# Layer-0 edge weighting and target/weight slot copies moved from the vector engine to the scalar engine, with shared scratch memory and re-based group counters

A Trainium2 kernel in raw Bass, reviewed for correctness before it was run.

## The reference

~~~python
import numpy as np
import jax
import jax.numpy as jnp
def _softmax(x, axis=-1):
    return jax.nn.softmax(x, axis=axis)
def _gelu(x):
    return jax.nn.gelu(x, approximate=True)
def _silu(x):
    return jax.nn.silu(x)
def _sigmoid(x):
    return jax.nn.sigmoid(x)
def _layernorm(x, axis=-1, eps=1e-05):
    m = jnp.mean(x, axis=axis, keepdims=True)
    v = jnp.var(x, axis=axis, keepdims=True)
    return (x - m) / jnp.sqrt(v + eps)
def _scatter_add(tgt, idx, src, axis=0):
    return tgt.at[idx].add(src)
def _segment_sum(src, seg, n):
    return jax.ops.segment_sum(src, seg, n)
kernel_name = 'mk_gnn_preln_d2_gnn_r8_0fe3b5'
def setup_inputs(seed: int=0):
    np.random.seed(seed)
    _w = jnp.asarray
    def _rec_inputs():
        import jax
        import jax.numpy as jnp
        _gk = jax.random.key(seed)
        x = -0.0005121 + 1.001 * jax.random.normal(jax.random.fold_in(_gk, 1), (6250, 64), jnp.float32)
        src = jax.random.randint(jax.random.fold_in(_gk, 2), (200000,), 0, 6250, jnp.int32)
        dst = jnp.minimum((6250 * jax.random.uniform(jax.random.fold_in(_gk, 3), (200000,)) ** 2.0).astype(jnp.int32), 49999)
        _o = jnp.argsort(dst, stable=True)
        src = src[_o]
        dst = dst[_o]
        edge_attr_64 = -2.25437e-05 + 0.999858 * jax.random.normal(jax.random.fold_in(_gk, 12), (200000, 64), jnp.float32)
        edge_weight = jax.random.uniform(jax.random.fold_in(_gk, 13), (200000,), jnp.float32, 0.0, 1)
        return (x, src, dst, edge_attr_64, edge_weight)
    x, src, dst, edge_attr_64, edge_weight = _rec_inputs()
    def _L0_gnn_setup():
        import jax, jax.numpy as jnp
        import numpy as np
        N_NODES = 6250
        N_EDGES = 100000
        D_IN = 64
        D_OUT = 64
        key = jax.random.key(seed)
        k_x, k_src, k_dst, k_w, k_b = jax.random.split(key, 5)
        x = jax.random.normal(k_x, (N_NODES, D_IN), dtype=jnp.float32)
        edge_src = jax.random.randint(k_src, (N_EDGES,), 0, N_NODES, dtype=jnp.int64)
        edge_dst = jax.random.randint(k_dst, (N_EDGES,), 0, N_NODES, dtype=jnp.int64)
        edge_w = jnp.ones((N_EDGES,), dtype=jnp.float32)
        W = jax.random.normal(k_w, (D_IN, D_OUT), dtype=jnp.float32) * (1.0 / np.sqrt(D_IN))
        b = jax.random.normal(k_b, (D_OUT,), dtype=jnp.float32) * 0.01
        return {'x': x, 'edge_src': edge_src, 'edge_dst': edge_dst, 'edge_w': edge_w, 'W': W, 'b': b}
    _L0_gnn_all = _L0_gnn_setup()
    _L0_gnn_in = {k: v for k, v in _L0_gnn_all.items() if k in ('W', 'b')}
    del _L0_gnn_all
    def _L1_gnn_setup():
        import jax, jax.numpy as jnp
        import numpy as np
        N_NODES = 12500
        N_EDGES = 125000
        D_NODE = 64
        D_EDGE = 64
        key = jax.random.key(seed)
        ks = jax.random.split(key, 8)
        node_features = jax.random.normal(ks[0], (N_NODES, D_NODE), dtype=jnp.float32)
        edge_features = jax.random.normal(ks[1], (N_EDGES, D_EDGE), dtype=jnp.float32)
        src = jax.random.randint(ks[2], (N_EDGES,), 0, N_NODES)
        tgt = jax.random.randint(ks[3], (N_EDGES,), 0, N_NODES)
        fan_msg = D_NODE + D_EDGE
        W_msg = jax.random.uniform(ks[4], (fan_msg, D_NODE), dtype=jnp.float32, minval=-1.0 / np.sqrt(fan_msg), maxval=1.0 / np.sqrt(fan_msg))
        b_msg = jnp.zeros((D_NODE,), dtype=jnp.float32)
        W_upd = jax.random.uniform(ks[5], (D_NODE, D_NODE), dtype=jnp.float32, minval=-1.0 / np.sqrt(D_NODE), maxval=1.0 / np.sqrt(D_NODE))
        b_upd = jnp.zeros((D_NODE,), dtype=jnp.float32)
        eps = jnp.zeros((1,), dtype=jnp.float32)
        return {'node_features': node_features, 'edge_features': edge_features, 'W_msg': W_msg, 'b_msg': b_msg, 'W_upd': W_upd, 'b_upd': b_upd, 'eps': eps, 'src': src, 'tgt': tgt}
    _L1_gnn_all = _L1_gnn_setup()
    _L1_gnn_in = {k: v for k, v in _L1_gnn_all.items() if k in ('W_msg', 'b_msg', 'W_upd', 'b_upd', 'eps')}
    del _L1_gnn_all
    return {'x': x, 'src': src, 'dst': dst, 'edge_attr_64': edge_attr_64, 'edge_weight': edge_weight, 'L0_gnn_W': _L0_gnn_in['W'], 'L0_gnn_b': _L0_gnn_in['b'], 'L1_gnn_W_msg': _L1_gnn_in['W_msg'], 'L1_gnn_b_msg': _L1_gnn_in['b_msg'], 'L1_gnn_W_upd': _L1_gnn_in['W_upd'], 'L1_gnn_b_upd': _L1_gnn_in['b_upd'], 'L1_gnn_eps': _L1_gnn_in['eps']}
def reference(x, src, dst, edge_attr_64, edge_weight, L0_gnn_W, L0_gnn_b, L1_gnn_W_msg, L1_gnn_b_msg, L1_gnn_W_upd, L1_gnn_b_upd, L1_gnn_eps):
    import jax
    import jax.numpy as jnp
    def _L0_gnn_ref(x, edge_src, edge_dst, edge_w, W, b):
        import jax, jax.numpy as jnp
        import numpy as np
        N_NODES = 6250
        N_EDGES = 100000
        D_IN = 64
        D_OUT = 64
        h = x @ W + b
        msgs = edge_w[:, None] * h[edge_src]
        agg = jax.ops.segment_sum(msgs, edge_dst, num_segments=N_NODES)
        deg = jax.ops.segment_sum(edge_w, edge_dst, num_segments=N_NODES)
        agg = agg / (deg[:, None] + 1e-06)
        return jax.nn.relu(agg)
    def _L1_gnn_ref(node_features, edge_features, W_msg, b_msg, W_upd, b_upd, eps, src, tgt):
        import jax, jax.numpy as jnp
        import numpy as np
        N_NODES = 12500
        N_EDGES = 125000
        D_NODE = 64
        D_EDGE = 64
        src_feats = node_features[src]
        msg_in = jnp.concatenate([src_feats, edge_features], axis=-1)
        messages = jax.nn.gelu(msg_in @ W_msg + b_msg)
        agg = jax.ops.segment_sum(messages, tgt, num_segments=node_features.shape[0])
        h = (1.0 + eps) * node_features + agg
        out = jax.nn.gelu(h @ W_upd + b_upd)
        return out
    h = jnp.maximum(_layernorm(x, axis=-1), 0.0)
    x = x + _L0_gnn_ref(h, src, dst, edge_weight, L0_gnn_W, L0_gnn_b)
    h = jnp.maximum(_layernorm(x, axis=-1), 0.0)
    x = x + _L1_gnn_ref(h, edge_attr_64, L1_gnn_W_msg, L1_gnn_b_msg, L1_gnn_W_upd, L1_gnn_b_upd, L1_gnn_eps, src, dst)
    return x
_drawn_inputs = setup_inputs
def setup_inputs(seed=0):
    import zlib
    import numpy as np
    out = dict(_drawn_inputs(seed))
    spreads = {'L1_gnn_b_msg': (0.0, 0.1), 'L1_gnn_b_upd': (0.0, 0.382)}
    factors = {'edge_weight': 3.58, 'L0_gnn_b': 8.0}
    for name, (base, spread) in spreads.items():
        noise = np.random.default_rng([zlib.crc32(name.encode()), seed]).standard_normal(out[name].shape)
        drawn = base * np.exp(spread * noise) if base else spread * noise
        out[name] = jnp.asarray(drawn.astype(out[name].dtype))
    for name, factor in factors.items():
        out[name] = (out[name] * factor).astype(out[name].dtype)
    return out
~~~

## The kernel before

This version passed the check below.

Parts that the change does not touch are left out, as marked.

~~~python
import concourse.bass as bass
from concourse import mybir
from contextlib import ExitStack
def two_layer_gnn(
    nc: bass.Bass,
    x: bass.AP,
    src: bass.AP,
    dst: bass.AP,
    edge_attr: bass.AP,
    edge_weight: bass.AP,
    W0: bass.AP,
    b0: bass.AP,
    W_msg: bass.AP,
    b_msg: bass.AP,
    W_upd: bass.AP,
    b_upd: bass.AP,
    eps: bass.AP,
    out: bass.AP,
):
    fp32 = mybir.dt.float32
    i32 = mybir.dt.int32
    u16 = mybir.dt.uint16
# ... lines 23 to 25 left out
    ALU = mybir.AluOpType
    ACT = mybir.ActivationFunctionType
    AX = mybir.AxisListType
    N, D = x.shape
    E = src.shape[0]
    P = 128
    PN = 125
    KN = 5
    CHUNK = PN * KN
    NC = N // CHUNK
    assert NC * CHUNK == N
    J = 8
    G = P * J
    SLOTS = 4
    NG = -(-E // G)
    NG = -(-NG // SLOTS) * SLOTS
    BODIES = NG // SLOTS
    LAST = NG - 1
    assert (NG - 1) * G < E <= NG * G
    TWICE = NG * G - E
    assert TWICE % J == 0
    WIN = 128
    MAXW = -(-N // WIN)
    DA = D + 1
    HALF = (P, NG - P)
    LN_EPS = 1e-5
    DEG_EPS = 1e-6
    NK = NC * KN
    JG = J - 1
    EXTRA = 2
    JP = [[JG - (layer == 0 and s == EXTRA) for s in range(SLOTS)] for layer in range(2)]
    SPLIT = 3
    PAIRS = NG // 2
    PE2 = 2 * P
    PE3 = 3 * P
    h0_table = nc.dram_tensor("h0_table", (N, D), fp32, kind="Internal").ap()
    p1_table = nc.dram_tensor("p1_table", (N, D), fp32, kind="Internal").ap()
    last_src = nc.dram_tensor("last_src", (2, NG, P), u16, kind="Internal").ap()
# ... lines 64 to 67 left out
    UC = 2
    UNITS = NC // UC
    UN = UC * KN
    UQ = UN // 2
    UD = UN * D
    BANK = 512
    assert UC * UNITS == NC and UQ == 5
    CONSTS = 7
    ctx = ExitStack()
    with ctx:
        def sb(name, shape, dt=fp32):
            return ctx.enter_context(nc.sbuf_tensor(name, shape, dt))
        def sem(name):
            return ctx.enter_context(nc.semaphore(name))
# ... lines 82 to 106 left out
        src_last = sb("src_last", [P, 2, 2, P], u16)
        src_tab = sb("src_tab", [P, NG * J], u16)
        dw_tab = sb("dw_tab", [P, NG, 2, J])
        stat = sb("stat", [P, 2, 4])
        stat_i = sb("stat_i", [P, 2, 1], i32)
        row_f = sb("row_f", [1, 3, NG])
        minus_row = sb("minus_row", [1, NG])
        row_i = sb("row_i", [1, NG, 4], i32)
        base_bc = sb("base_bc", [P, NG])
        x_sb = sb("x_sb", [PN, NC, KN * D])
        h_sb = sb("h_sb", [PN, NC, KN * D])
        sq = sb("sq", [PN, 2, UC, KN * D])
        ln_m = sb("ln_m", [PN, 6, NK])
        deg = sb("deg", [PN, 2, UC, KN])
        sums_sb = sb("sums_sb", [DA, N + WIN])
        hT = sb("hT", [P, 2, UQ * PN])
        idx = sb("idx", [P, SLOTS, J], i32)
        rows = sb("rows", [P, SLOTS, J, DA])
        ea = sb("ea", [P, SLOTS, J * D])
        eT = sb("eT", [P, J // 2 * P])
        pre = sb("pre", [P, 2, J * D])
        msg = sb("msg", [P, 2, J * D])
        dw = sb("dw", [P, 2, 2, J])
        onehot = sb("onehot", [P, 2, J, WIN])
        tick = sb("tick", [1, SLOTS])
        ps = ctx.enter_context(nc.psum_tensor("ps", [P, 8, 512], fp32))
        psW = [ps[:, 0, 0:WIN], ps[:, 7, 0:WIN]]
        psT = ps[:, 1, :]
        psM = ps[:, 2, :]
        psR = [ps[:, 3:5, :], ps[:, 5:7, :]]
        psU = [ps[:, 1 + 2 * i:3 + 2 * i, :] for i in range(2)]
        psN = [ps[:, 1 + i, :] for i in range(2)]
        psH = ps[:, 5:7, :]
        psP = [ps[:, 0, :], ps[:, 7, :]]
        psS = ps[:, 7, :]
        psG = [ps[:, 3 + i, 0:SPLIT * D] for i in range(2)]
        psX = ps[:, 5, 0:SPLIT * D]
        s_w = sem("weights_loaded")
# ... lines 145 to 155 left out
        s_srct = sem("src_table_part")
        s_dwt = sem("target_weight_table_part")
        s_stats = sem("group_stats_ready")
        s_stat_t = sem("group_stats_transposed")
# ... lines 160 to 226 left out
        def _(sp):
# ... lines 228 to 233 left out
            def load_edges(to, a, loaded):
                sp.dma_start(to[:, 0, :], a[0:P * G].rearrange("(r e) -> r e", e=G)).then_inc(loaded, 16)
                sp.dma_start(to[0:HALF[1] - 1, 1, :],
                             a[P * G:LAST * G].rearrange("(r e) -> r e", e=G)).then_inc(loaded, 16)
                sp.dma_start(to[HALF[1] - 1:HALF[1], 1, :],
                             a[E - G:E].rearrange("(r e) -> r e", e=G)).then_inc(loaded, 16)
# ... lines 240 to 260 left out
            sp.dma_start(W0_sb[0:D, 0:D], W0).then_inc(s_w, 16)
            sp.dma_start(W0_sb[D:DA, 0:D], b0.rearrange("(a n) -> a n", a=1)).then_inc(s_w, 16)
            sp.dma_start(bm_bc[:, :], b_msg.rearrange("(a n) -> a n", a=1).to_broadcast([PN, D])).then_inc(s_w, 16)
            for h in range(2):
                sp.dma_start(W1a_sb[h * D:(h + 1) * D, h * D:(h + 1) * D], W_msg[0:D, :]).then_inc(s_w, 16)
                sp.dma_start(W1b_sb[h * D:(h + 1) * D, h * D:(h + 1) * D], W_msg[D:2 * D, :]).then_inc(s_w, 16)
            sp.dma_start(Wu_sb[0:D, :], W_upd).then_inc(s_w, 16)
            sp.dma_start(Wu_sb[D:DA, :], b_upd.rearrange("(a n) -> a n", a=1)).then_inc(s_w, 16)
            sp.dma_start(eps_sb[:, :], eps.rearrange("(a n) -> a n", a=1).to_broadcast([P, 1])).then_inc(s_w, 16)
            def load_ea(g, s):
# ... lines 271 to 298 left out
            for s in range(SLOTS):
                sp.wait_ge(s_et, (BODIES - 2) * SLOTS + s + 1)
                load_ea((BODIES - 1) * SLOTS + s, s)
                if s == 0:
# ... lines 303 to 308 left out
        def _(pool):
            nc.gpsimd.memset(ident[:, :], 0.0).then_inc(s_identf, 1)
            pool.wait_ge(s_identf, 1)
            nc.gpsimd.affine_select(out=ident[:, :], in_=ident[:, :], compare_op=ALU.not_equal, fill=1.0,
                                    base=0, pattern=[[-1, P]], channel_multiplier=1).then_inc(s_const, 1)
            nc.gpsimd.iota(iota_i[:, :], pattern=[[1, WIN]], base=0, channel_multiplier=0).then_inc(s_const, 1)
            nc.gpsimd.memset(rows[:, :, :, D:DA], 1.0).then_inc(s_const, 1)
            nc.gpsimd.iota(node_i[:, :], pattern=[[1, 1]], base=0,
                           channel_multiplier=KN).then_inc(s_const, 1)
            nc.gpsimd.memset(sums_sb[:, :], 0.0).then_inc(s_zero, 1)
# ... lines 319 to 324 left out
            for layer, table in ((0, h0_table), (1, p1_table)):
                if layer == 1:
                    pool.wait_ge(s_agg, UNITS)
                    nc.gpsimd.memset(sums_sb[D:DA, :], 1.0).then_inc(s_ones, 1)
                pool.wait_ge(s_tabw[layer], UNITS * 16)
                with pool.Fori(layer * BODIES + 1, (layer + 1) * BODIES + 1) as turn:
                    for s in range(SLOTS):
                        pool.wait_ge(s_const, CONSTS)
                        pool.wait_ge(s_idx[s], turn)
                        pool.wait_ge(s_used[s], turn)
                        for j in range(JP[layer][s]):
                            nc.gpsimd.indirect_dma_start(
                                out=rows[:, s, j, 0:D], out_offset=None, in_=table[:, :],
                                in_offset=bass.IndirectOffsetOnAxis(ap=idx[:, s, j:j + 1].bitcast(u32), axis=0),
                            ).then_inc(s_gat[s], 16)
        @block.scalar
        def _(act):
            def copy_idx(g, s):
                nc.scalar.copy(idx[:, s, :], src_tab[:, bass.ds(g * J, J)]).then_inc(s_idx[s], 1)
            def square(layer, u):
                act.wait_ge(s_sub[layer], u + 1)
                if u >= 2:
                    act.wait_ge(s_var[layer], u - 1)
                nc.scalar.activation(sq[:, u % 2, :, :], unit(h_sb, u), ACT.Square).then_inc(s_sq[layer], 1)
            def root(layer, u):
                at = slice(u * UN, (u + 1) * UN)
                act.wait_ge(s_var[layer], u + 1)
                nc.scalar.activation(ln_m[:, 3, at], ln_m[:, 2, at], ACT.Sqrt).then_inc(s_std[layer], 1)
            def high(layer, u):
                nc.scalar.copy(split_to(u)[:, :, 0:D], rows3(unit(h_sb, u))).then_inc(s_hi[layer], 1)
            def middle(layer, u):
                act.wait_ge(s_rest[layer], u + 1)
                nc.scalar.copy(split_to(u)[:, :, D:2 * D], rows3(sq[:, u % 2, :, :])).then_inc(s_mid[layer], 1)
            def take(first, to, done):
                for half in range(2):
                    r = HALF[half]
                    act.wait_ge(s_tr, first + half + 1)
                    for m in range(2):
                        last = nc.scalar.copy(
                            to[:, 4 * m:4 * m + 4, half * P:half * P + r],
                            psR[half][:, m, :].rearrange("p (j g) -> p j g", g=P)[:, :, 0:r])
                    last.then_inc(done, 1)
            for u in range(UNITS + 1):
                if u < UNITS:
                    square(0, u)
                if u:
                    root(0, u - 1)
            act.wait_ge(s_src, 48)
            nc.scalar.copy(src_last[:, 0, :, :], src_raw[:, 0, :].rearrange("r (p j) -> r j p", j=J)[:, JG - 1:J, :])
            nc.scalar.copy(src_last[0:HALF[1], 1, :, :],
                           src_raw[0:HALF[1], 1, :].rearrange("r (p j) -> r j p", j=J)[:, JG - 1:J, :]).then_inc(s_last, 1)
            take(0, src_tab[:, :].rearrange("p (g j) -> p j g", j=J), s_srct)
            act.wait_ge(s_srct, 2)
            for s in range(SLOTS):
                copy_idx(s, s)
            act.wait_ge(s_h[0], UNITS)
            for u in range(UNITS):
                high(0, u)
            take(2, dw_tab[:, :, 0, :].rearrange("p g j -> p j g"), s_dwt)
            for u in range(UNITS):
                middle(0, u)
            take(4, dw_tab[:, :, 1, :].rearrange("p g j -> p j g"), s_dwt)
            with act.Fori(0, BODIES - 1) as b:
                for s in range(SLOTS):
                    act.wait_ge(s_gat[s], (b + 1) * (16 * JP[0][s]))
                    copy_idx((b + 1) * SLOTS + s, s)
            for s in range(SLOTS):
                act.wait_ge(s_gat[s], BODIES * 16 * JP[0][s])
                copy_idx(s, s)
            act.wait_ge(s_scale, 1)
            for u in range(UNITS + 2):
                if u >= 2:
                    v = u - 2
                    act.wait_ge(s_ht, v + 1)
                    if v >= 2:
                        act.wait_ge(s_tab, v - 1)
                        act.wait_ge(s_seed[0], v - 1)
                    nc.scalar.copy(hT[:, v % 2, 0:4 * PN], psH[:, 0, 0:4 * PN])
                    nc.scalar.copy(hT[:, v % 2, 4 * PN:5 * PN], psH[:, 1, 0:PN]).then_inc(s_htc, 1)
                if u < UNITS:
                    square(1, u)
                if 1 <= u <= UNITS:
                    root(1, u - 1)
                if u >= 2:
                    act.wait_ge(s_htc, v + 1)
                    for q in range(UQ):
                        last = nc.scalar.activation(nodes_of(v * UN + 2 * q + 1), hT[D:P, v % 2, q * PN:(q + 1) * PN],
                                                    ACT.Copy, scale=scale1[D:P, 0:1])
                    last.then_inc(s_seed[1], 1)
            act.wait_ge(s_picked[0], NG)
            for u in range(UNITS):
                act.wait_ge(s_tabc, u + 1)
                high(1, u)
                if u:
                    middle(1, u - 1)
            middle(1, UNITS - 1)
            def message(b, s):
                act.wait_ge(s_et, b * SLOTS + (s + 1))
                nc.scalar.copy(eT[:, :], psT[:, :]).then_inc(s_etc, 1)
                act.wait_ge(s_used[s], b + (1 + BODIES + 1))
                act.wait_ge(s_done, b * SLOTS + (s + 1))
                nc.scalar.activation(msg[:, s % 2, :], pre[:, s % 2, :], ACT.Gelu_apprx_tanh).then_inc(s_msg, 1)
            with act.Fori(0, BODIES - 1) as b:
                for s in range(SLOTS):
                    message(b, s)
                    copy_idx((b + 1) * SLOTS + s, s)
            for s in range(SLOTS):
                message(BODIES - 1, s)
            for c in range(NC):
                act.wait_ge(s_fin_mm, c + 1)
                nc.scalar.activation(h_sb[:, c, :], psN[c % 2][0:PN, 0:KN * D], ACT.Gelu_apprx_tanh).then_inc(s_fin_g, 1)
        @block.tensor
        def _(pe):
            pe.wait_ge(s_const, CONSTS)
            def turn(a, half, to):
                r = HALF[half]
                v = a[0:r, half, :].rearrange("r (p j) -> r j p", j=J)
                for j in range(J):
                    last = nc.tensor.transpose(to[:, j // 4, (j % 4) * P:(j % 4) * P + r],
                                               v[:, j, :], ident[0:r, 0:r])
                last.then_inc(s_tr, 1)
            pe.wait_ge(s_srcf, 1)
            turn(src_f, 0, psR[0])
            turn(src_f, 1, psR[1])
# ... lines 449 to 460 left out
            pe.wait_ge(s_rowf, 1)
            nc.tensor.matmul(psS[:, 0:NG], ones_row[:, :], row_f[:, 0, :],
                             start=True, stop=True).then_inc(s_base_ps, 1)
            pe.wait_ge(s_wt, 48)
            for half in range(2):
                pe.wait_ge(s_dwt, half + 1)
                turn(w_raw, half, psR[half])
            def gather(layer, b, s, shift):
                g = b * SLOTS + (s + shift)
                pair = 2 * b + (s + shift) // 2
                at = (s + shift) % 2 * P
                pe.wait_ge(s_pick[layer], pair + 1)
                if shift:
                    pe.wait_ge(s_prow[layer], g)
                for n in range(NK):
                    last = nc.tensor.matmul(psG[(s + shift) % 2], pick[(s + shift) // 2 % 2][0:PN, n, at:at + P],
                                            parts[:, n, :], start=(n == 0), stop=(n == NK - 1))
                last.then_inc(s_picked[layer], 1)
            def extra(q):
# ... lines 480 to 482 left out
                return last
            def next_extra(b, s, last_body):
                if s == 0:
                    extra(2)
                elif s == 1:
                    extra(3).then_inc(s_xpicked, 1)
                elif s == 2 and not last_body:
                    pe.wait_ge(s_half, b + 1)
                    pe.wait_ge(s_xrow, b + 1)
                    extra(0)
                elif s == 3 and not last_body:
                    extra(1).then_inc(s_xused, 1)
            def windows(layer, b, s, lhs, width):
                g = b * SLOTS + s
                pe.wait_ge(s_oh[layer], b * SLOTS + (s + 1))
                pe.wait_ge(s_acc[layer], b * SLOTS + (s + 1))
                def product(done):
                    for j in range(J):
                        last = nc.tensor.matmul(psW[s % 2][0:width, :], lhs(j), onehot[:, s % 2, j, :],
                                                start=(j == 0), stop=(j == J - 1))
                    last.then_inc(done[layer], 1)
                product(s_win)
                count = pe.value_load(row_i[0:1, bass.ds(g, 1), 1], min_val=1, max_val=MAXW)
                with pe.If(count > 1):
                    before = pe.value_load(row_i[0:1, bass.ds(g, 1), 2], min_val=0, max_val=MAXW * NG)
                    with pe.Fori(0, count - 1) as i:
                        pe.wait_ge(s_more_oh[layer], before + i + 1)
                        product(s_more_win)
            pe.wait_ge(s_parts[0], UNITS)
            pe.wait_ge(s_dwt, 4)
            gather(0, 0, 0, 0)
            extra(0)
            extra(1).then_inc(s_xused, 1)
            pe.wait_ge(s_tables, 1)
            def first(b, last_body):
                for s in range(SLOTS):
                    if not (last_body and s == SLOTS - 1):
                        gather(0, b, s, 1)
                    next_extra(b, s, last_body)
                    pe.wait_ge(s_gat[s], (b + 1) * (16 * JP[0][s]))
                    pe.wait_ge(s_prow[0], b * SLOTS + (s + 2))
                    if s == EXTRA:
                        pe.wait_ge(s_xrow, b + 1)
                    windows(0, b, s, lambda j, s=s: rows[:, s, j, :], DA)
            with pe.Fori(0, BODIES - 1) as b:
                first(b, False)
            first(BODIES - 1, True)
            for s in range(SLOTS):
                pe.wait_ge(s_used[s], BODIES + 1)
            pe.wait_ge(s_acc[0], NG + 2)
            pe.wait_ge(s_w, 16 * 10)
            def sums_product(sums, c, W, width, to):
                v = sums[:, c * CHUNK:(c + 1) * CHUNK].rearrange("f (p k) -> f k p", k=KN)
                for k in range(KN):
                    last = nc.tensor.matmul(to[0:PN, k * width:(k + 1) * width], v[:, k, :], W,
                                            start=True, stop=True)
                return last
            for u in range(UNITS + 2):
                if u < UNITS:
                    if u >= 2:
                        pe.wait_ge(s_x1, u - 1)
                    for i in range(UC):
                        last = sums_product(sums_sb, u * UC + i, W0_sb[:, :], DA, psU[u % 2][:, i, :])
                    last.then_inc(s_agg, 1)
                if u >= 2:
# ... lines 548 to 551 left out
                    flat = unit(h_sb, v).rearrange("p c e -> p (c e)")
                    for q in range(UQ):
                        last = nc.tensor.transpose(psH[:, q // 4, q % 4 * PN:(q % 4 + 1) * PN],
                                                   flat[:, q * P:(q + 1) * P], ident[0:PN, 0:PN])
                    last.then_inc(s_ht, 1)
                    pe.wait_ge(s_htc, v + 1)
                    if v:
                        pe.wait_ge(s_tabc, v)
                    for q in range(UQ):
                        last = nc.tensor.matmul(psP[q // 4][0:PN, q % 4 * P:(q % 4 + 1) * P],
                                                hT[:, v % 2, q * PN:(q + 1) * PN], W1a_sb[:, :],
                                                start=True, stop=True)
                    last.then_inc(s_tab, 1)
            def edge_transpose(b, s, shift):
                slot = (s + shift) % SLOTS
                g = b * SLOTS + (s + shift)
                pe.wait_ge(s_ea[slot], (b + (s + shift) // SLOTS + 1) * 16)
                if shift:
                    pe.wait_ge(s_etc, g)
                for q in range(J // 2):
                    last = nc.tensor.transpose(psT[:, q * P:(q + 1) * P], ea[:, slot, q * P:(q + 1) * P],
                                               ident[:, :])
                last.then_inc(s_et, 1)
            def edge_product(b, s, shift):
                g = b * SLOTS + (s + shift)
                pe.wait_ge(s_etc, g + 1)
                if shift:
                    pe.wait_ge(s_used[s], b + (1 + BODIES + 1))
                for q in range(J // 2):
                    last = nc.tensor.matmul(psM[:, q * P:(q + 1) * P], eT[:, q * P:(q + 1) * P],
                                            W1b_sb[:, :], start=True, stop=True)
                last.then_inc(s_em, 1)
            pe.wait_ge(s_tabc, UNITS)
            edge_transpose(0, 0, 0)
            pe.wait_ge(s_parts[1], UNITS)
            gather(1, 0, 0, 0)
            edge_product(0, 0, 0)
            def second(b, last_body):
                for s in range(SLOTS):
                    if not (last_body and s == SLOTS - 1):
                        edge_transpose(b, s, 1)
                        gather(1, b, s, 1)
                        edge_product(b, s, 1)
                    pe.wait_ge(s_msg, b * SLOTS + (s + 1 + 2))
                    windows(1, b, s, lambda j, s=s: msg[:, s % 2, j * D:(j + 1) * D], D)
            with pe.Fori(0, BODIES - 1) as b:
                second(b, False)
            second(BODIES - 1, True)
            pe.wait_ge(s_done, NG + 2)
            pe.wait_ge(s_ones, 1)
            pe.wait_ge(s_acc[1], NG + 2)
            for c in range(NC):
                if c >= 2:
                    pe.wait_ge(s_fin_g, c - 1)
                sums_product(sums_sb, c, Wu_sb[:, :], D, psN[c % 2]).then_inc(s_fin_mm, 1)
        @block.vector
        def _(dve):
            at = [0, 0]
            def meta(ins):
                at[0] += 1
                ins.then_inc(s_dvm, 1)
                dve.wait_ge(s_dvm, at[0])
            def step(ins):
                at[1] += 1
# ... lines 616 to 619 left out
            step(nc.vector.memset(W0_sb[:, :], 0.0))
            nc.vector.memset(W0_sb[D:DA, D:DA], 1.0)
            nc.vector.memset(ones_row[:, :], 1.0).then_inc(s_const, 1)
            def m(q, u):
# ... lines 624 to 631 left out
            def variance(layer, u):
                dve.wait_ge(s_sq[layer], u + 1)
                step(nc.vector.tensor_reduce(m(4, u), rows3(sq[:, u % 2, :, :]), AX.X, ALU.add))
                nc.vector.tensor_scalar(m(2, u), m(4, u), 1.0 / D, LN_EPS,
                                        ALU.mult, ALU.add).then_inc(s_var[layer], 1)
            def normed(layer, u):
                dve.wait_ge(s_std[layer], u + 1)
                step(nc.vector.reciprocal(m(5, u), m(3, u)))
                nc.vector.scalar_tensor_tensor(out=rows3(unit(h_sb, u)), in0=rows3(unit(h_sb, u)), scalar=0.0,
                                               in1=mb(5, u), op0=ALU.max, op1=ALU.mult).then_inc(s_h[layer], 1)
            def rest(layer, u):
                dve.wait_ge(s_hi[layer], u + 1)
# ... lines 644 to 664 left out
            for half in range(2):
                r = HALF[half]
                nc.vector.tensor_reduce(stat[0:r, half, 0:1], dst_f[0:r, half, :], AX.X, ALU.min)
                meta(nc.vector.tensor_reduce(stat[0:r, half, 1:2], dst_f[0:r, half, :], AX.X, ALU.max))
                meta(nc.vector.tensor_tensor(stat[0:r, half, 2:3], stat[0:r, half, 1:2], stat[0:r, half, 0:1],
                                             ALU.subtract))
                meta(nc.vector.tensor_copy(stat_i[0:r, half, :], stat[0:r, half, 2:3]))
                meta(nc.vector.tensor_scalar(stat_i[0:r, half, :], stat_i[0:r, half, :], 7, None,
                                             ALU.logical_shift_right))
                last = nc.vector.tensor_scalar_add(stat[0:r, half, 3:4], stat_i[0:r, half, :], 1.0)
            last.then_inc(s_stats, 1)
            dve.wait_ge(s_stat_t, 1)
            meta(nc.vector.tensor_copy(row_f[:, 0:2, :],
                                       psS[0:1, :].rearrange("a (q g) -> a q g", q=2)[:, :, 0:NG]))
            nc.vector.tensor_tensor_scan(row_f[:, 2, :], row_f[:, 1, :], minus_row[:, :], 0.0,
                                         ALU.add, ALU.add).then_inc(s_rowf, 1)
            dve.wait_ge(s_rowf, 1)
            meta(nc.vector.scalar_tensor_tensor(out=row_f[:, 2, :], in0=row_f[:, 2, :], scalar=1.0,
                                                in1=row_f[:, 1, :], op0=ALU.add, op1=ALU.subtract))
            meta(nc.vector.tensor_copy(row_i[:, :, 0:3].rearrange("a g q -> a q g"), row_f[:, :, :]))
            rest(0, 0)
            rest(0, 1)
            dve.wait_ge(s_base_ps, 1)
            meta(nc.vector.tensor_copy(base_bc[:, :], psS[:, 0:NG]))
            dve.wait_ge(s_dwt, 2)
            meta(nc.vector.tensor_tensor(dw_tab[:, :, 0, :], dw_tab[:, :, 0, :],
                                         base_bc[:, :].unsqueeze(2).to_broadcast([P, NG, J]), ALU.subtract))
            meta(nc.vector.memset(dw_tab[0:TWICE // J, LAST, 0, :], -1e6))
            def onehots(layer, par, done):
                for j in range(J):
                    if layer == 0:
                        last = nc.vector.tensor_scalar(onehot[:, par, j, :], iota[:, :], dw[:, par, 0, j:j + 1],
                                                       dw[:, par, 1, j:j + 1], ALU.is_equal, ALU.mult)
                    else:
                        last = nc.vector.tensor_scalar(onehot[:, par, j, :], iota[:, :], dw[:, par, 0, j:j + 1],
                                                       None, ALU.is_equal)
                last.then_inc(done, 1)
            def first_onehots(layer, b, s, shift):
                g = b * SLOTS + (s + shift)
                par = (s + shift) % 2
                nc.vector.tensor_copy(dw[:, par, :, :], dw_tab[:, bass.ds(g, 1), :, :].rearrange(
                    "p a q j -> p (a q) j")).then_inc(s_dw[layer], 1)
                dve.wait_ge(s_dw[layer], b * SLOTS + (s + shift + 1))
                onehots(layer, par, s_oh[layer])
            def width(layer, i):
                return PE3 if layer == 0 and i == 0 else PE2
            def offsets(layer, i, turn, q):
                w = width(layer, i)
                dve.wait_ge(s_bc[layer][i], turn * (32 if w == PE3 else 16))
                nc.vector.tensor_scalar(src_off[:, 0:w], src_bc[:, i, 0:w], node_f[:, 0:1], None,
                                        ALU.subtract).then_inc(s_off[layer], 1)
                dve.wait_ge(s_off[layer], q + 1)
            def pick_half(layer, i, half):
                w = width(layer, i)
                for n in range(half * NK // 2, (half + 1) * NK // 2):
                    last = nc.vector.tensor_scalar(pick[i][0:PN, n, 0:w], src_off[:, 0:w],
                                                   float(n // KN * CHUNK + n % KN), None, ALU.is_equal)
                if half == 1:
                    last.then_inc(s_pick[layer], 1)
                return last
            def next_pick(layer, b, s):
                if s % 2:
                    dve.wait_ge(s_picked[layer], b * SLOTS + (s + 1))
                    if layer == 0 and s == 1:
                        dve.wait_ge(s_xused, b + 1)
                    offsets(layer, (s + 3) // 2 % 2, b + ((s + 3) // 4 + 1), 2 * b + (s + 3) // 2)
                    last = pick_half(layer, (s + 3) // 2 % 2, 0)
                    if layer == 0 and s == 1:
                        last.then_inc(s_half, 1)
                else:
                    pick_half(layer, (s // 2 + 1) % 2, 1)
            def first_pick(layer):
# ... lines 737 to 739 left out
            def second_pick(layer):
                dve.wait_ge(s_pick[layer], 1)
                offsets(layer, 1, 1, 1)
                pick_half(layer, 1, 0)
            def picked_rows(layer, b, s, shift):
                slot = (s + shift) % SLOTS
                dve.wait_ge(s_picked[layer], b * SLOTS + (s + shift + 1))
                nc.vector.tensor_reduce(rows[:, slot, JG, 0:D], psG[slot % 2].rearrange("p (q d) -> p d q", q=SPLIT),
                                        AX.X, ALU.add).then_inc(s_prow[layer], 1)
            def extra_rows(b):
                dve.wait_ge(s_xpicked, b + 1)
                nc.vector.tensor_reduce(rows[:, EXTRA, JG - 1, 0:D], psX.rearrange("p (q d) -> p d q", q=SPLIT),
                                        AX.X, ALU.add).then_inc(s_xrow, 1)
            def windows_of(b, s):
                g = b * SLOTS + s
                base = dve.value_load(row_i[0:1, bass.ds(g, 1), 0], min_val=0, max_val=N - 1)
                count = dve.value_load(row_i[0:1, bass.ds(g, 1), 1], min_val=1, max_val=MAXW)
                return base, count
            def sums(layer, b, s, width, base, count):
                g = b * SLOTS + s
                par = s % 2
                dve.wait_ge(s_win[layer], b * SLOTS + (s + 1))
                dve.wait_ge(s_acc[layer], b * SLOTS + (s + 2))
                to = sums_sb[0:width, bass.ds(base, WIN)]
                nc.vector.tensor_tensor(to, to, psW[par][0:width, :], ALU.add).then_inc(s_acc[layer], 1)
                with dve.If(count > 1):
                    before = dve.value_load(row_i[0:1, bass.ds(g, 1), 2], min_val=0, max_val=MAXW * NG)
                    dve.wait_ge(s_acc[layer], b * SLOTS + (s + 3))
                    dve.sem_inc(s_passed, 1)
                    with dve.Fori(0, count - 1) as i:
                        k = before + i + 1
                        nc.vector.tensor_scalar_add(dw[:, par, 0, :], dw[:, par, 0, :],
                                                    -float(WIN)).then_inc(s_more_dw[layer], 1)
                        dve.wait_ge(s_more_dw[layer], k)
                        onehots(layer, par, s_more_oh[layer])
                        dve.wait_ge(s_more_win[layer], k)
                        at_node = nc.s_assert_within(base + i * WIN + WIN, 0, N - 1, skip_runtime_bounds_check_because=(
                            "a group has just enough windows to reach its greatest target, which is below N"))
                        to = sums_sb[0:width, bass.ds(at_node, WIN)]
                        nc.vector.tensor_tensor(to, to, psW[par][0:width, :], ALU.add).then_inc(s_more_acc[layer], 1)
                        dve.wait_ge(s_more_acc[layer], k)
                nc.vector.memset(tick[:, s:s + 1], 0.0).then_inc(s_used[s] if layer == 0 else s_done, 1)
            for u in range(UNITS):
                low(0, u)
                if u + 2 < UNITS:
                    rest(0, u + 2)
            dve.wait_ge(s_tr, 6)
            first_pick(0)
            dve.wait_ge(s_dwt, 4)
            nc.vector.memset(tick[:, :], 0.0).then_inc(s_tables, 1)
            dve.wait_ge(s_zero, 1)
            first_onehots(0, 0, 0, 0)
            second_pick(0)
            picked_rows(0, 0, 0, 0)
            def first(b, last_body):
                for s in range(SLOTS):
                    if not (last_body and s == SLOTS - 1):
                        first_onehots(0, b, s, 1)
                    if not last_body or s == 0:
                        next_pick(0, b, s)
                    if last_body and s == 1:
                        dve.wait_ge(s_picked[0], NG - 2)
                        dve.wait_ge(s_xpicked, BODIES)
                        first_pick(1)
                    base, count = windows_of(b, s)
                    if not (last_body and s == SLOTS - 1):
                        picked_rows(0, b, s, 1)
                        if s == 1:
                            extra_rows(b)
                    else:
                        dve.wait_ge(s_picked[0], NG)
                        second_pick(1)
                    sums(0, b, s, DA, base, count)
            with dve.Fori(0, BODIES - 1) as b:
                first(b, False)
            first(BODIES - 1, True)
            def residual(u):
                dve.wait_ge(s_agg, u + 1)
# ... lines 818 to 860 left out
            for u in range(UNITS):
                if u + 1 < UNITS:
                    rest(1, u + 1)
                low(1, u)
            def message_sum(b, s, shift):
                slot = (s + shift) % SLOTS
                g = b * SLOTS + (s + shift)
                dve.wait_ge(s_em, g + 1)
                dve.wait_ge(s_gat[slot], BODIES * 16 * JP[0][slot] + (b + (s + shift) // SLOTS + 1) * (16 * JG))
                dve.wait_ge(s_prow[1], g + 2)
                dve.wait_ge(s_msg, g + 1)
                nc.vector.tensor_tensor(pre[:, slot % 2, :].rearrange("p (j d) -> p j d", d=D),
                                        psM.rearrange("p (j d) -> p j d", d=D), rows[:, slot, :, 0:D],
                                        ALU.add).then_inc(s_used[slot], 1)
            first_onehots(1, 0, 0, 0)
            picked_rows(1, 0, 0, 0)
            message_sum(0, 0, 0)
            def second(b, last_body):
                for s in range(SLOTS):
                    if not (last_body and s == SLOTS - 1):
# ... lines 881 to 894 left out
_INS = ["x", "src", "dst", "edge_attr_64", "edge_weight", "L0_gnn_W", "L0_gnn_b", "L1_gnn_W_msg",
        "L1_gnn_b_msg", "L1_gnn_W_upd", "L1_gnn_b_upd", "L1_gnn_eps"]
_OUTS = [((6250, 64), "float32")]
def kernel(**inputs):
# ... lines 899 to 904 left out
    for name in _INS:
        a = _np.ascontiguousarray(inputs[name])
        arrays[f"in_{name}_dram"] = a
        args.append(nc.dram_tensor(f"in_{name}_dram", a.shape, _mybir.dt.from_np(a.dtype), kind="ExternalInput").ap())
    for i, (shape, dtype) in enumerate(_OUTS):
        dt = _mybir.dt.from_np(_np.dtype(dtype))
        args.append(nc.dram_tensor(f"out_{i}_dram", shape, dt, kind="ExternalOutput").ap())
# ... lines 912 to 916 left out
~~~

## The change

The edge weight of layer 0 is taken out of the one-hot construction and applied on the scalar engine, which writes weighted copies of the gathered rows into a two-deep buffer `wrows` that the matmuls read. The per-group target/weight copies into `dw` also move to the scalar engine, running two groups ahead in four slots, so the vector engine builds a plain one-hot in both layers. `wrows`, `hT`, `pre` and `msg` share one buffer `room`, because they belong to successive phases. `s_used` now means that the gathered rows have been consumed, and `s_done` counts finished groups over both layers.

~~~diff
--- before.py
+++ after.py
@@ -118,16 +118,18 @@
         sq = sb("sq", [PN, 2, UC, KN * D])
         ln_m = sb("ln_m", [PN, 6, NK])
         deg = sb("deg", [PN, 2, UC, KN])
         sums_sb = sb("sums_sb", [DA, N + WIN])
-        hT = sb("hT", [P, 2, UQ * PN])
         idx = sb("idx", [P, SLOTS, J], i32)
         rows = sb("rows", [P, SLOTS, J, DA])
         ea = sb("ea", [P, SLOTS, J * D])
         eT = sb("eT", [P, J // 2 * P])
-        pre = sb("pre", [P, 2, J * D])
-        msg = sb("msg", [P, 2, J * D])
-        dw = sb("dw", [P, 2, 2, J])
+        room = sb("room", [P, 4 * J * D])
+        pre = room[:, 0:2 * J * D].rearrange("p (i e) -> p i e", i=2)
+        msg = room[:, 2 * J * D:].rearrange("p (i e) -> p i e", i=2)
+        wrows = room[:, 0:2 * J * DA].rearrange("p (i j f) -> p i j f", i=2, j=J)
+        hT = room[:, 0:2 * UQ * PN].rearrange("p (i e) -> p i e", i=2)
+        dw = sb("dw", [P, SLOTS, 2, J])
         onehot = sb("onehot", [P, 2, J, WIN])
         tick = sb("tick", [1, SLOTS])
         ps = ctx.enter_context(nc.psum_tensor("ps", [P, 8, 512], fp32))
         psW = [ps[:, 0, 0:WIN], ps[:, 7, 0:WIN]]
@@ -338,8 +340,11 @@
                                 in_offset=bass.IndirectOffsetOnAxis(ap=idx[:, s, j:j + 1].bitcast(u32), axis=0),
                             ).then_inc(s_gat[s], 16)
         @block.scalar
         def _(act):
+            def copy_dw(layer, g, slot):
+                nc.scalar.copy(dw[:, slot, :, :].rearrange("p q j -> p (q j)"),
+                               dw_tab[:, bass.ds(g, 1), :, :].rearrange("p a q j -> p (a q j)")).then_inc(s_dw[layer], 1)
             def copy_idx(g, s):
                 nc.scalar.copy(idx[:, s, :], src_tab[:, bass.ds(g * J, J)]).then_inc(s_idx[s], 1)
             def square(layer, u):
                 act.wait_ge(s_sub[layer], u + 1)
@@ -383,15 +388,36 @@
             take(2, dw_tab[:, :, 0, :].rearrange("p g j -> p j g"), s_dwt)
             for u in range(UNITS):
                 middle(0, u)
             take(4, dw_tab[:, :, 1, :].rearrange("p g j -> p j g"), s_dwt)
+            act.wait_ge(s_tables, 1)
+            act.wait_ge(s_dwt, 4)
+            for s in range(2):
+                copy_dw(0, s, s)
+            def first(b, last_body):
+                for s in range(SLOTS):
+                    g = b * SLOTS + s
+                    act.wait_ge(s_gat[s], (b + 1) * (16 * JP[0][s]))
+                    if last_body:
+                        copy_idx(s, s)
+                    else:
+                        copy_idx((b + 1) * SLOTS + s, s)
+                    act.wait_ge(s_done, g + 1)
+                    if last_body and s >= 2:
+                        copy_dw(1, s - 2, s - 2)
+                    else:
+                        copy_dw(0, g + 2, (s + 2) % SLOTS)
+                    act.wait_ge(s_dw[0], g + 1)
+                    act.wait_ge(s_prow[0], g + 2)
+                    if s == EXTRA:
+                        act.wait_ge(s_xrow, b + 1)
+                    for j in range(J):
+                        last = nc.scalar.activation(wrows[:, s % 2, j, :], rows[:, s, j, :], ACT.Copy,
+                                                    scale=dw[:, s, 1, j:j + 1])
+                    last.then_inc(s_used[s], 1)
             with act.Fori(0, BODIES - 1) as b:
-                for s in range(SLOTS):
-                    act.wait_ge(s_gat[s], (b + 1) * (16 * JP[0][s]))
-                    copy_idx((b + 1) * SLOTS + s, s)
-            for s in range(SLOTS):
-                act.wait_ge(s_gat[s], BODIES * 16 * JP[0][s])
-                copy_idx(s, s)
+                first(b, False)
+            first(BODIES - 1, True)
             act.wait_ge(s_scale, 1)
             for u in range(UNITS + 2):
                 if u >= 2:
                     v = u - 2
@@ -421,16 +447,19 @@
             def message(b, s):
                 act.wait_ge(s_et, b * SLOTS + (s + 1))
                 nc.scalar.copy(eT[:, :], psT[:, :]).then_inc(s_etc, 1)
                 act.wait_ge(s_used[s], b + (1 + BODIES + 1))
-                act.wait_ge(s_done, b * SLOTS + (s + 1))
+                act.wait_ge(s_done, b * SLOTS + (NG + s + 1))
                 nc.scalar.activation(msg[:, s % 2, :], pre[:, s % 2, :], ACT.Gelu_apprx_tanh).then_inc(s_msg, 1)
             with act.Fori(0, BODIES - 1) as b:
                 for s in range(SLOTS):
                     message(b, s)
+                    copy_dw(1, b * SLOTS + (s + 2), (s + 2) % SLOTS)
                     copy_idx((b + 1) * SLOTS + s, s)
             for s in range(SLOTS):
                 message(BODIES - 1, s)
+                if s < 2:
+                    copy_dw(1, NG - SLOTS + s + 2, s + 2)
             for c in range(NC):
                 act.wait_ge(s_fin_mm, c + 1)
                 nc.scalar.activation(h_sb[:, c, :], psN[c % 2][0:PN, 0:KN * D], ACT.Gelu_apprx_tanh).then_inc(s_fin_g, 1)
         @block.tensor
@@ -518,18 +547,14 @@
                 for s in range(SLOTS):
                     if not (last_body and s == SLOTS - 1):
                         gather(0, b, s, 1)
                     next_extra(b, s, last_body)
-                    pe.wait_ge(s_gat[s], (b + 1) * (16 * JP[0][s]))
-                    pe.wait_ge(s_prow[0], b * SLOTS + (s + 2))
-                    if s == EXTRA:
-                        pe.wait_ge(s_xrow, b + 1)
-                    windows(0, b, s, lambda j, s=s: rows[:, s, j, :], DA)
+                    pe.wait_ge(s_used[s], b + 2)
+                    windows(0, b, s, lambda j, s=s: wrows[:, s % 2, j, :], DA)
             with pe.Fori(0, BODIES - 1) as b:
                 first(b, False)
             first(BODIES - 1, True)
-            for s in range(SLOTS):
-                pe.wait_ge(s_used[s], BODIES + 1)
+            pe.wait_ge(s_done, NG + 2)
             pe.wait_ge(s_acc[0], NG + 2)
             pe.wait_ge(s_w, 16 * 10)
             def sums_product(sums, c, W, width, to):
                 v = sums[:, c * CHUNK:(c + 1) * CHUNK].rearrange("f (p k) -> f k p", k=KN)
@@ -596,9 +621,9 @@
                     windows(1, b, s, lambda j, s=s: msg[:, s % 2, j * D:(j + 1) * D], D)
             with pe.Fori(0, BODIES - 1) as b:
                 second(b, False)
             second(BODIES - 1, True)
-            pe.wait_ge(s_done, NG + 2)
+            pe.wait_ge(s_done, 2 * NG + 2)
             pe.wait_ge(s_ones, 1)
             pe.wait_ge(s_acc[1], NG + 2)
             for c in range(NC):
                 if c >= 2:
@@ -688,25 +713,17 @@
             meta(nc.vector.tensor_copy(base_bc[:, :], psS[:, 0:NG]))
             dve.wait_ge(s_dwt, 2)
             meta(nc.vector.tensor_tensor(dw_tab[:, :, 0, :], dw_tab[:, :, 0, :],
                                          base_bc[:, :].unsqueeze(2).to_broadcast([P, NG, J]), ALU.subtract))
-            meta(nc.vector.memset(dw_tab[0:TWICE // J, LAST, 0, :], -1e6))
-            def onehots(layer, par, done):
+            nc.vector.memset(dw_tab[0:TWICE // J, LAST, 0, :], -1e6).then_inc(s_tables, 1)
+            def onehots(slot, done):
                 for j in range(J):
-                    if layer == 0:
-                        last = nc.vector.tensor_scalar(onehot[:, par, j, :], iota[:, :], dw[:, par, 0, j:j + 1],
-                                                       dw[:, par, 1, j:j + 1], ALU.is_equal, ALU.mult)
-                    else:
-                        last = nc.vector.tensor_scalar(onehot[:, par, j, :], iota[:, :], dw[:, par, 0, j:j + 1],
-                                                       None, ALU.is_equal)
+                    last = nc.vector.tensor_scalar(onehot[:, slot % 2, j, :], iota[:, :], dw[:, slot, 0, j:j + 1],
+                                                   None, ALU.is_equal)
                 last.then_inc(done, 1)
             def first_onehots(layer, b, s, shift):
-                g = b * SLOTS + (s + shift)
-                par = (s + shift) % 2
-                nc.vector.tensor_copy(dw[:, par, :, :], dw_tab[:, bass.ds(g, 1), :, :].rearrange(
-                    "p a q j -> p (a q) j")).then_inc(s_dw[layer], 1)
                 dve.wait_ge(s_dw[layer], b * SLOTS + (s + shift + 1))
-                onehots(layer, par, s_oh[layer])
+                onehots((s + shift) % SLOTS, s_oh[layer])
             def width(layer, i):
                 return PE3 if layer == 0 and i == 0 else PE2
             def offsets(layer, i, turn, q):
                 w = width(layer, i)
@@ -767,27 +784,25 @@
                     dve.wait_ge(s_acc[layer], b * SLOTS + (s + 3))
                     dve.sem_inc(s_passed, 1)
                     with dve.Fori(0, count - 1) as i:
                         k = before + i + 1
-                        nc.vector.tensor_scalar_add(dw[:, par, 0, :], dw[:, par, 0, :],
+                        nc.vector.tensor_scalar_add(dw[:, s, 0, :], dw[:, s, 0, :],
                                                     -float(WIN)).then_inc(s_more_dw[layer], 1)
                         dve.wait_ge(s_more_dw[layer], k)
-                        onehots(layer, par, s_more_oh[layer])
+                        onehots(s, s_more_oh[layer])
                         dve.wait_ge(s_more_win[layer], k)
                         at_node = nc.s_assert_within(base + i * WIN + WIN, 0, N - 1, skip_runtime_bounds_check_because=(
                             "a group has just enough windows to reach its greatest target, which is below N"))
                         to = sums_sb[0:width, bass.ds(at_node, WIN)]
                         nc.vector.tensor_tensor(to, to, psW[par][0:width, :], ALU.add).then_inc(s_more_acc[layer], 1)
                         dve.wait_ge(s_more_acc[layer], k)
-                nc.vector.memset(tick[:, s:s + 1], 0.0).then_inc(s_used[s] if layer == 0 else s_done, 1)
+                nc.vector.memset(tick[:, s:s + 1], 0.0).then_inc(s_done, 1)
             for u in range(UNITS):
                 low(0, u)
                 if u + 2 < UNITS:
                     rest(0, u + 2)
             dve.wait_ge(s_tr, 6)
             first_pick(0)
-            dve.wait_ge(s_dwt, 4)
-            nc.vector.memset(tick[:, :], 0.0).then_inc(s_tables, 1)
             dve.wait_ge(s_zero, 1)
             first_onehots(0, 0, 0, 0)
             second_pick(0)
             picked_rows(0, 0, 0, 0)
~~~

## The check

The check is the build for the chip, then a run in the instruction-level simulator with its race detector on. The run must end, and the outputs must be finite and agree with the reference within bounds. The ways it can end:

A. it passes
B. a data race: two accesses to the same memory (SBUF, PSUM or DRAM) that nothing orders, a PSUM bank conflict among them
C. a semaphore race: a wait that different increments can meet, or an increment or clear that is not ordered with a wait and can change what the wait sees
D. deadlock or hang: instructions wait on each other for ever, whether the build finds the cycle, the simulator stops, or the run times out
E. NaN or inf turns up in an output or on the way
F. wrong values: finite, but they differ from the reference by more than the check allows
G. a read of memory that was never written or still holds another tile's data, or an access out of bounds
H. the build refuses the kernel: no space, an operand or instruction that the hardware rules do not allow, or a check of the builder such as low-precision accumulation
I. the chip stops the program with an error

## The review, before the run

Constants: NG = 196, BODIES = 49, SLOTS = 4, J = 8, TWICE // J = 88. From the old waits, the starting values are `s_used` 1, `s_done` 2, `s_acc` 2, `s_msg` 2 and `s_prow` 1.

**`dw` slots.** ACT writes group g+2 into slot (g+2)%4 after `act.wait_ge(s_done, g + 1)`. That value is 2 + (g-1), so group g-2, the slot's last user, is finished, including its extra windows that rewrite `dw[:, s, 0, :]`.
- Layer 0 makes 2 + 48·4 + 2 = 196 copies. The last body's s = 2, 3 write layer 1's groups 0 and 1 into slots 0 and 1, freed by groups 192 and 193.
- Layer 1 makes 2 + 192 + 2 = 196 copies. Its groups 2 and 3 need slots 2 and 3. `s_done` ≥ 197 and ≥ 198 mean groups 194 and 195 are done.
- The largest dynamic index is 47·4 + 5 = 193, inside 196.
- ACT's own read of the weight pointer is guarded by `act.wait_ge(s_dw[0], g + 1)`.

**`dw_tab`.** The target half is finished by the memset that now increments `s_tables`, after a waited subtract. The weight half is ACT's own and is guarded by `s_dwt` ≥ 4. DVE no longer reads the table, so dropping its own wait is safe. `first_pick(0)` still has `s_tr` ≥ 6.

**`wrows`.** ACT overwrites half g%2 after group g-2 is done. DVE signals that only after `s_win` and any `s_more_win`, so PE's repeated products are covered. PE reads after `pe.wait_ge(s_used[s], b + 2)`, which is 1 + (b+1).

**`rows`.** Pool refills a slot after ACT's last activation increments `s_used`. ACT has by then waited on `s_gat`, `s_prow` and, for slot 2, `s_xrow`. DVE's next write of row 7 or 6 follows its sums for the slot's earlier group. That chain is ACT, `s_used`, PE, `s_win`, DVE. The ones column reaches ACT through `s_const`, Pool's wait, the gather and `s_gat`.

**`room`.** It holds 2048 words: `wrows` 0–1039, `hT` 0–1249, `pre` 0–1023, `msg` 1024–2047.
- `wrows` to `hT`: PE waits on `s_done` ≥ 198 before the work that leads to `s_ht`, and ACT waits on `s_ht`.
- `hT` to `pre`: PE's reads precede `s_tabc`. ACT's reads precede its `s_etc` increment, which leads to `s_em` and `message_sum`. DVE's own reads precede its `s_tabc` increments, on which PE waits before the products that raise `s_em`.
- `hT` to `msg`: ACT waits on `s_used`, which DVE raises after its reads.

SBUF use falls, since the separate `hT` goes.

**Two engines incrementing `s_used`.** ACT makes counts 2–50 and DVE makes 51 onward. ACT's last increment reaches DVE through PE's windows before DVE's first, so no wait can be met by the wrong one. The `s_done` waits of layer 1 and the tail move by NG: `NG + s + 1` and `2 * NG + 2`.

**Deadlock.** At group g, DVE wants `dw` of group g+1, copied by ACT at iteration g-1. That needs group g-3 done and the weighting of g-2, whose `picked_rows` ran at DVE iteration g-3. ACT's weighting of g needs `picked_rows(g)` from DVE iteration g-1. The extra row for s = 2 comes from DVE's s = 1. In layer 1 the copy follows `message(g-1)`, which `sums(g-1)` already needed. No cycle appears.

**Numerics and rules.** Weight times row in fp32, then a 0/1 one-hot, is the same sum, and the ones column still gives the degree. Masked edges keep target -1e6, so their finite rows meet a zero. A Copy activation with a [P,1] scale already exists in the seed step. The Trainium skill's page "ScalarE: Activation LUTs" gives scale as a per-partition operand.

**Least trusted.** The starting increments of `s_done` are not shown and were previously needed only in layer 1. If they came between the layers, ACT would hang at group 0. They most likely sit with the other starting values at kernel start. An unseen wait on `s_tables`, now raised earlier, is the other doubt.

Chances: A 87%, B 4%, C 2%, D 3%, E 0.5%, F 1.5%, G 0.5%, H 1%, I 0.5%.

Forecast: A.

## The result

The version failed with a data race.

~~~text
RaceCondition: Single-core race (core 0)
WRITE(src_off) without proper synchronization with prior op READ(src_off) which is DVE instruction #191, but this WRITE is only synchronized with DVE instructions through #158.
Prior Instruction I-3636 : DVE TensorScalarPtr out=[dt.bfloat16@pick_all_set+31744:[[32000, 125], [1, 256]]] in=[dt.int16@src_off_set:[[384, 125], [1, 256]], 5629] op0=AluOpType.is_equal reverse0=False op1=AluOpType.bypass reverse1=False apply_transpose=False is_tensor_scalar_addr=False is_scalar_tensor_tensor=False is_tensor_tensor_scan=False negate_second_output=False  update:S[pick0_ready]++1
Current Instruction I-3758 : DVE TensorScalarPtr wait:S[src_broadcast0_0]>=R[DVE_tmp_3755] out=[dt.int16@src_off_set:[[384, 125], [1, 384]]] in=[dt.uint16@src_bc_set:[[768, 125], [1, 384]], dt.float32@node_f_set:[[1, 125], [1, 1]]] op0=AluOpType.subtract reverse0=False op1=AluOpType.bypass reverse1=False apply_transpose=False is_tensor_scalar_addr=False is_scalar_tensor_tensor=False is_tensor_tensor_scan=False negate_second_output=False  update:S[src_offset0_ready]++1
~~~

## The repair

A later version passed the same check. Against the failing version:

~~~diff
--- before.py
+++ after.py
@@ -736,18 +736,19 @@
                 for n in range(half * NK // 2, (half + 1) * NK // 2):
                     last = nc.vector.tensor_scalar(pick[i][0:PN, n, 0:w], src_off[:, 0:w],
                                                    float(n // KN * CHUNK + n % KN), None, ALU.is_equal)
                 if half == 1:
                     last.then_inc(s_pick[layer], 1)
                 return last
             def next_pick(layer, b, s):
                 if s % 2:
                     dve.wait_ge(s_picked[layer], b * SLOTS + (s + 1))
+                    dve.wait_ge(s_pick[layer], 2 * b + (s + 3) // 2)
                     if layer == 0 and s == 1:
                         dve.wait_ge(s_xused, b + 1)
                     offsets(layer, (s + 3) // 2 % 2, b + ((s + 3) // 4 + 1), 2 * b + (s + 3) // 2)
                     last = pick_half(layer, (s + 3) // 2 % 2, 0)
                     if layer == 0 and s == 1:
                         last.then_inc(s_half, 1)
                 else:
                     pick_half(layer, (s // 2 + 1) % 2, 1)
             def first_pick(layer):
@@ -809,18 +810,19 @@
             def first(b, last_body):
                 for s in range(SLOTS):
                     if not (last_body and s == SLOTS - 1):
                         first_onehots(0, b, s, 1)
                     if not last_body or s == 0:
                         next_pick(0, b, s)
                     if last_body and s == 1:
                         dve.wait_ge(s_picked[0], NG - 2)
                         dve.wait_ge(s_xpicked, BODIES)
+                        dve.wait_ge(s_pick[0], PAIRS)
                         first_pick(1)
                     base, count = windows_of(b, s)
                     if not (last_body and s == SLOTS - 1):
                         picked_rows(0, b, s, 1)
                         if s == 1:
                             extra_rows(b)
                     else:
                         dve.wait_ge(s_picked[0], NG)
                         second_pick(1)
~~~

## Which parts matter

Each of these was run through the same check:

- only the part of the repair at lines 745 to 745 (from `if layer == 0 and s == 1:`) of the failing version: passed the check
- only the part of the repair at lines 818 to 818 (from `first_pick(1)`) of the failing version: failed with a data race, as before

## Why

The racing buffer is `src_off`, which the change does not touch. There is one such buffer. `offsets` writes it, and both halves of a pair's `pick_half` read it. In `next_pick` an odd `s` runs `offsets` and half 0, and the next even `s` runs half 1. The following odd `s` then overwrites `src_off`, so that write must come after the half-1 reads. All of this is on DVE.

Before the change, `first_onehots` supplied the order as a side effect. DVE itself issued `nc.vector.tensor_copy(dw[:, par, :, :], ...)` with `.then_inc(s_dw[layer], 1)`, then waited on that count. The call stands before `next_pick` on every trip, so by the time `offsets` ran, a DVE instruction later than the half-1 reads was known to be complete.

The change moves the copy to ACT. The wait line `dve.wait_ge(s_dw[layer], b * SLOTS + (s + shift + 1))` stays, but ACT now meets it, and through ACT's own waits it no longer reaches DVE work as recent as the half-1 reads.

The two instructions in the message can be placed.
- The prior one has scalar 5629 = 9·625 + 4, which is n = 49, the last of half 1. It has width 256 and increments `pick0_ready`. That is layer 0, i = 1, so `pick_half` at s = 0.
- The current one writes 384 columns, so layer 0, i = 0. `(s + 3) // 2 % 2` is 0 for s = 1. Its wait uses a register, so it lies in the `Fori` body.

No wait between the two covers the read.
- `s_picked` ≥ 4b+2 follows the gather of group 4b+1, pair 2b, which needs only `s_pick` ≥ 2b+1. The half-1 read makes it 2b+2.
- `s_xused` follows `extra(1)`, issued earlier on PE.
- `s_win` for group 4b follows one-hots and `picked_rows` issued before that half.
- `s_acc` ≥ 4b+2 reaches only the previous group's add.
- The self-wait on `s_acc` in `dve.If(count > 1)` would cover it, but only for a group with several windows.

The numbers in the message fit the first trip. If #158 is `picked_rows(0, 0, 0, 0)`, eight one-hots and 25 pick instructions follow, and 158 + 33 = 191. That record reaches DVE again through `s_prow`, ACT, `s_used`, PE and `s_win`. This placement rests on the assumption that only such instructions are numbered.

The line that repairs it is `dve.wait_ge(s_pick[layer], 2 * b + (s + 3) // 2)` in `next_pick`. For s = 1 it asks for 2b+2, the very increment carried by the racing read. For s = 3 it asks for 2b+3, the half just done at s = 2, which was exposed in the same way: `s_picked` ≥ 4b+4 needs only pair 2b+1. It cures the fault, because the write now waits for the read to complete. Run alone, this part passed.

The other line, `dve.wait_ge(s_pick[0], PAIRS)`, failed as before when run alone, and is not needed. In the last body the existing `dve.wait_ge(s_xpicked, BODIES)` already implies it. On PE, `gather(0, b, 1, 1)` for group 194 waits for `s_pick` ≥ 98 = PAIRS, and it stands before `extra(3).then_inc(s_xpicked, 1)`.

The evidence does not settle whether layer 1 needs the new wait. Its loop body is partly left out, and no run separates the layers.

## On a chip

Harm looks unlikely. About eleven Vector instructions and a wait on PE stand between the read and the write, and the Trainium skill's page "VectorE: DVE Perf Modes" describes a flush after each op. The stale-data hazards that page measures between two consecutive Vector ops are reads after writes, which a single intervening op removes; a write after a read like this one is not measured there, so only the checker is shown to object.

## The review in hindsight

The review chose A and gave B 4%. It worked through `dw`, `dw_tab`, `wrows`, `rows` and `room`, the memory named in the diff, and never `src_off`. It did see the decisive fact: "At group g, DVE wants `dw` of group g+1, copied by ACT at iteration g-1." It used that only to look for a cycle. It did not ask whether `s_dw` had ordered anything besides `dw`.

Printed code showed otherwise. The deleted `tensor_copy` made the wait on `s_dw` a DVE wait on DVE's own progress, placed just before `next_pick`. `offsets` and `pick_half` share `src_off[:, 0:w]` with no second copy. `second_pick` also guards the same reuse openly with `dve.wait_ge(s_pick[layer], 1)` before `offsets`, while `next_pick` has no such line. Asking what else stood behind the removed self-wait would have led to the `s_picked` count, which is one pair short.

The checks of the `dw` slots, `wrows`, the `s_used` hand-over and the re-based `s_done` counts were not contradicted by any run.

## What to carry to other kernels

When an increment moves from one engine to another, list everything that the old wait ordered, not only the buffer it is named after. Here a DVE wait on a DVE instruction also covered DVE's earlier instructions (DMAs that an engine issues are not covered in this way), and single-buffered scratch elsewhere may rest on such a wait. For each such scratch buffer, find the wait that covers its last read before the next write, and compare the counts. Where no wait covers it, give that reuse its own wait on the increment carried by the last read, as the one needed line of the repair does.
